# A change to a kernel

A Trainium2 kernel in raw Bass. Each change is traced through the code before it is run; then its result is given, and at the end why.

## The inputs

From the reference program:

~~~python
kernel_name = 'mk_macaron_d1_jaxref_r8_2928b3'
~~~

The reference program's inputs, by name, type and shape:

~~~text
L0_attn_hidden_states: float32 [8, 256, 128]
L0_attn_Wq: float32 [128, 128]
L0_attn_Wk: float32 [128, 128]
L0_attn_Wv: float32 [128, 128]
L0_attn_conv_q: float32 [128, 4]
L0_attn_conv_k: float32 [128, 4]
L0_attn_conv_v: float32 [128, 4]
L0_attn_Wb: float32 [128, 4]
L0_attn_fir_s: float32 [128, 3]
L0_attn_fir_m: float32 [128, 15]
L0_attn_fir_l: float32 [128, 64]
L0_attn_gW1: float32 [2688, 256]
L0_attn_gb1: float32 [256]
L0_attn_gW2: float32 [256, 20]
L0_attn_gb2: float32 [20]
L0_attn_log_tau: float32 [4]
L0_attn_eps_logit: float32 [4, 5]
L0_attn_norm_w: float32 [32]
L0_attn_Wo: float32 [128, 128]
L0_ffn_w1_w: float32 [512, 128]
L0_ffn_w1_s: float32 [512]
L0_ffn_w2_w: float32 [512, 128]
L0_ffn_w2_s: float32 [512]
L0_ffn_h1_w: float32 [512, 512]
L0_ffn_h1_s: float32 [512]
L0_ffn_h2_w: float32 [512, 512]
L0_ffn_h2_s: float32 [512]
L0_ffn_w3_w: float32 [128, 512]
L0_ffn_w3_s: float32 [128]
~~~

## The kernel

This version passes the check below. Parts that the changes do not touch are left out, as marked.

~~~python
from contextlib import ExitStack
import concourse.bass as bass
from concourse import mybir
ALU = mybir.AluOpType
ACT = mybir.ActivationFunctionType
AX_X = mybir.AxisListType.X
F32 = mybir.dt.float32
F32R = mybir.dt.float32r
B, L, D, H, P = 8, 256, 128, 4, 5
DH = D // H
HID = 512
KT = HID // 128
TILE = 512
NT = B * L // TILE
NCH = L // DH
TAPS = 4
PAD = 4
HIST, WIN = 64, 96
# ... lines 19 to 25 stand in the diff
    s += [("mean", f, 0), ("mean", f, 1)]
    s += [("turn", 2, 1)] if last else [("flag", f, 0), ("scan", f, 1)]
    s += [("var", f, 0), ("var", f, 1)]
    for a in range(0, NT, 2):
        b = a + 1
        more = a + 2 < NT
        if more and not last:
            s += [("up", f, a), ("flag", f, 1), ("up", f, b), ("in", f, a + 2), ("in", f, b + 2)]
# ... lines 34 to 52 left out
FIR_ORDER = (0, 1, 4, 5, 8, 9, 12, 13, 10, 11, 14, 15, 2, 3, 6, 7)
def sums(q):
    return [(k, 2, q) for k in ("r1", "r2", "r3")]
def att_steps():
    s = []
    for t in range(2):
        s += [("qkv", 2, t), ("mean", 2, t + 2), ("window", 2, 2 * t), ("window", 2, 2 * t + 1),
              ("var", 2, t + 2), ("sumsq", 2, t)]
# ... lines 61 to 90 stand in the diff
    return RING_A.get(kind, 0), RING_D.get(kind, 0)
def before(kinds, weight=lambda s: 1):
    out, n = {}, 0
    for s in STEPS:
        out[s] = n
# ... lines 96 to 98 left out
ANY = {s[0] for s in STEPS}
A_AT, _ = before(ANY, lambda s: ring_of(s)[0])
D_AT, _ = before(ANY, lambda s: ring_of(s)[1])
LAYERS = ("up", "hid1", "hid2")
SET_AT, _ = before(LAYERS)
USED_AT, _ = before(("hid1", "hid2", "down"))
USERS = [s for s in STEPS if s[0] in ("hid1", "hid2", "down")]
# ... lines 106 to 124 stand in the diff
    with ctx:
        def sb(name, shape, dt=F32, c=ctx):
            return c.enter_context(nc.sbuf_tensor(name, shape, dt))
        def sem(name):
            return ctx.enter_context(nc.semaphore(name))
        ps_a = [ctx.enter_context(nc.psum_tensor(f"ps_a{i}", [128, 512], F32)) for i in range(NRING)]
        ps_d = ctx.enter_context(nc.psum_tensor("ps_d", [128, NRING, 512], F32))
# ... lines 132 to 137 left out
        eye = sb("eye", [128, DH])
# ... lines 139 to 145 left out
        vec = sb("vec", [128, 56])
        ct = ExitStack()
        toep = sb("toep", [128, 2, H, WIN, 8], F32, ct)
        ct.close()
        wst_1 = sb("w_in1", [128, 6144])
# ... lines 151 to 164 left out
        arena = sb("arena", [128, ARENA], F32, c2)
        xnp = sb("xnp", [128, 2, B, PAD + L], F32R, c2)
        c2.close()
        c3 = ExitStack()
        acts.append(sb("acts1", [128, 3, 2, KT, TILE], F32R, c3))
        sb("small1", [128, AO["xt"] - AO["small"]], F32, c3)
        w_f.append(sb("w_f1", [128, 5632], F32R, c3))
        gbuf_1 = sb("gbuf1", [128, 4, TILE], F32, c3)
# ... lines 173 to 179 stand in the diff
        c3.close()
        def at(name, *shape):
            n = 1
            for s in shape:
                n *= s
            v = arena[:, AO[name]:AO[name] + n]
            if len(shape) == 1:
                return v
            names = "abcdef"[:len(shape)]
            return v.rearrange(f"p ({' '.join(names)}) -> p {' '.join(names)}", **dict(zip(names, shape)))
# ... lines 190 to 198 left out
        kq = at("kq", 2, 16, 128)
        kn = at("kn", 16, 128)
        vb = at("vb", 16, 128)
        vpad = at("vpad", B, HIST + L)
        vt = [at(f"vt{g}", 128, 32) for g in range(G)]
        alt = [at("alt", G, H, NCH, 3, DH)[:, 1 - g] for g in range(G)]
        xt = at("xt", G, H, NCH, DH)
# ... lines 206 to 219 stand in the diff
        o_sq = at("osq", DH, DH)
        o_c = at("oc", 2 * TILE)
        sm = at("small", 1536)
        qs = at("qs", 10, TILE)
        sq_p = at("sq", 2, DH, DH)
        lg = [at("lg", 2 * TILE), at("paths", G, P, 2 * TILE)[:, 1, 0]]
# ... lines 226 to 232 stand in the diff
        x_dram = d["x"].rearrange("(a j p) c -> a p j c", j=4, p=128)
        out_dram = out.rearrange("(a j p) c -> a p j c", j=4, p=128)
        tflat = toep[:, :, :, :, :].rearrange("p a h d x -> p (a h d x)")
        taps = tflat[:, 0:1536]
        proj = tflat[:, 1536:2048].rearrange("p (i n) -> p i n", i=4)
# ... lines 238 to 244 left out
        ms, var, rt, t2 = (sm[:, 704 + 32 * k:736 + 32 * k] for k in range(4))
# ... lines 246 to 248 left out
        def vc(name, i=0, n=1):
            return vec[:, V[name] + i:V[name] + i + n]
# ... lines 251 to 259 left out
        def x_ready(e, f, t):
            if f == 0:
                e.wait_ge(S["act_a"], A_AT[("in", 0, t)] + 1)
            elif f == 2:
                e.wait_ge(S["dve_d"], D_AT[("down", 0, t)] + 1)
            else:
                e.wait_ge(S["dve_d"], D_AT[("wo", 2, t)] + 1)
        def part_entry(e, f):
            if f == 2:
                e.wait_ge(S["dve_d"], D_AT[("down", 0, NT - 1)] + 1)
# ... lines 270 to 279 left out
        def load_weights(e, stage, first, second, rest):
            e.dma_start(stage[:, 0:512], d["w1"]).then_inc(first, 16)
            e.dma_start(stage[:, 512:1024], d["w2"]).then_inc(first, 16)
# ... lines 283 to 289 left out
                rows = bass.AP(d["fir"].tensor, d["fir"].offset + (4 * h + grp) * 384 * 8, [[24, WIN], [8, WIN], [1, 8]])
# ... lines 291 to 293 left out
        def _(e):
# ... lines 295 to 300 left out
            e.dma_start(taps, d["taps"].to_broadcast([128, 1536])).then_inc(S["ld_proj"], 16)
# ... lines 302 to 304 left out
            for pair in range(2):
                if pair:
                    e.wait_ge(S["pe_a"], A_AT[("gsum", 0, 0)] + 1)
                for h2 in range(2):
                    r = D + 128 * (2 * pair + h2)
                    src = bass.AP(d["gW1"].tensor, d["gW1"].offset + r * 2 * D,
                                  [[2 * D, 128], [HID * 2 * D, P], [1, 2 * D]])
                    e.dma_start(g_rows[:, h2], src).then_inc(S["ld_gate"], 16)
            e.wait_ge(S["conv_round"], 1)
            e.wait_ge(S["mask_done"], 1)
            load_toep(e, 0)
            load_toep(e, 1)
            e.wait_ge(S["pe_d"], D_AT[("gram", 2, 1)] + H)
# ... lines 318 to 324 stand in the diff
                e.dma_start(out_dram[t], store[t]).then_inc(S["st_out"], 16)
            e.wait_ge(S["st_out"], 16 * NT)
        @blk.gpsimd
        def _(e):
            step = [0]
            def own(ins):
                step[0] += 1
                ins.then_inc(S["pool_step"], 1)
                e.wait_ge(S["pool_step"], step[0])
            own(e.memset(vc("lneps"), LN_EPS))
            e.memset(vc("rt0"), 0.0).then_inc(S["eps_set"], 1)
# ... lines 336 to 341 left out
            e.tensor_tensor(cent_w[:, :], ident[:, :], mean_w[:, :], ALU.subtract).then_inc(S["consts"], 1)
# ... lines 343 to 347 left out
            for which, op in ((0, ALU.is_gt), (1, ALU.is_ge)):
                own(e.affine_select(out=mtmp[:, which], in_=mtmp[:, which], compare_op=op, fill=0.0,
                                    base=0, pattern=[[1, 128]], channel_multiplier=-1))
            for q in range(4):
# ... lines 352 to 357 stand in the diff
            own(e.memset(xnp[:, 0, :, 0:PAD].bitcast(F32), 0.0))
            e.memset(xnp[:, 1, :, 0:PAD].bitcast(F32), 0.0).then_inc(S["xn_pad"], 1)
            part_entry(e, 2)
            own(e.memset(vpad[:, :, 0:HIST], 0.0))
            e.memset(vec[:, 54:55], 0.0).then_inc(S["pad_zero"], 1)
            e.wait_ge(S["dve_xn"], VAR_AT[("var", 2, NT - 1)] + 1)
            own(e.memset(at("tinv0", DH * DH), 0.0))
            e.memset(at("tinv0", DH * DH)[:, 0:DH * DH:DH + 1], 1.0).then_inc(S["eye_done"], 1)
            e.wait_ge(S["pe_a"], A_AT[("qkv", 2, NT - 1)] + 4)
# ... lines 367 to 385 stand in the diff
            def own(ins):
                step[0] += 1
                ins.then_inc(S["act_step"], 1)
            def settle():
                e.wait_ge(S["act_step"], step[0])
            e.dma_start(vec[:, 0:NVEC], d["vec"]).then_inc(S["ld_vec"], 16)
            e.wait_ge(S["eps_set"], 1)
            own(e.activation(vc("rt0"), vc("lneps"), ACT.Abs_reciprocal_sqrt))
            def numbers():
# ... lines 395 to 398 left out
                own(e.activation(vc("eeps", 0, P), vc("epsl", 0, P), ACT.Exp, scale=-1.0))
                settle()
                e.activation(vc("lntau"), vc("etau"), ACT.Ln, bias=1.0).then_inc(S["vec_act"], 1)
            def squares(q):
                p, g = STATS[q]
                if q >= 2:
                    e.wait_ge(S["dve_stat"], q - 1)
                if p == 4:
# ... lines 407 to 413 stand in the diff
            def late(kind, i):
                if kind == "soft":
                    e.wait_ge(S["dve_sub"], i + 1)
                    e.activation(ex5[:, i], ex5[:, i], ACT.Exp).then_inc(S["act_exp"], 1)
                    preload(ACT.Gelu if i else ACT.Abs_reciprocal_sqrt)
                elif kind == "osq":
                    r = slice(HB * (i % 2), HB * (i % 2) + HB)
                    e.wait_ge(S["summed"], i if i else 1)
                    e.activation(o_sq[:, r], paths[0][:, i // 2, r], ACT.Square).then_inc(S["act_osq"], 1)
                elif kind == "rms":
                    e.wait_ge(S["dve_ms"], i + 1)
                    e.activation(rt, var, ACT.Abs_reciprocal_sqrt).then_inc(S["act_rms"], 1)
                    preload(ACT.Gelu if i else ACT.Sqrt)
            for s in STEPS:
                kind, f, i = s
                a, dd = A_AT[s], D_AT[s]
# ... lines 430 to 433 left out
                if kind == "in":
                    e.wait_ge(S["pe_a"], a + 1)
                    e.activation(tile(x_t, i), bank[:, :], ACT.Copy).then_inc(S["act_a"], 1)
# ... lines 437 to 439 left out
                elif kind == "gsum":
                    r = slice(64 * i, 64 * i + 64)
                    e.wait_ge(S["pe_a"], a + 1)
                    e.activation(gate_s[r, :], bank[r, 0:2 * D], ACT.Copy).then_inc(S["act_a"], 1)
                elif kind == "mean":
# ... lines 445 to 447 left out
                    e.wait_ge(S["pe_d"], dd + 1)
                    e.activation(lnb[f]["sq"][:, i % 2], ps_d[:, dd % NRING], ACT.Square).then_inc(S["act_sq"], 1)
# ... lines 450 to 459 left out
                elif kind == "up":
# ... lines 461 to 464 left out
                    for m in range(KT + 1):
                        if m < KT:
# ... lines 467 to 470 left out
                            e.activation(gbuf[f][:, gi % 4], ps_a[(a + m) % NRING][:, :], ACT.Silu,
                                         scale=vc("s1", m)).then_inc(S["act_a"], 1)
# ... lines 473 to 501 left out
                elif kind == "qkv":
# ... lines 503 to 507 left out
                    for w in range(4):
                        e.wait_ge(S["pe_a"], a + w + 1)
                        src = ps_a[(a + w) % NRING][:, :]
                        if w == 2:
                            e.activation(vpad[:, 2 * i:2 * i + 2, HIST:HIST + L],
                                         src.rearrange("p (b t) -> p b t", b=2), ACT.Silu).then_inc(S["act_a"], 1)
                        elif w == 3:
                            e.activation(qs[:, 4 + k2], src, ACT.Tanh, scale=0.5).then_inc(S["act_a"], 1)
                        else:
                            e.activation(qs[:, 2 * w + k2], src, ACT.Silu).then_inc(S["act_a"], 1)
                    e.wait_ge(S["act_a"], a + 2)
                    for w in range(2):
                        e.activation(qs[:, 6 + 2 * w + k2], qs[:, 2 * w + k2], ACT.Square).then_inc(S["act_ss"], 1)
                elif kind == "sumsq":
                    for w in range(2):
                        y = ny[:, 2 * w + i % 2]
                        e.wait_ge(S["pe_d"], dd + w + 1)
                        own(e.activation(y, ps_d[:, (dd + w) % NRING], ACT.Abs_reciprocal_sqrt, bias=vc("l2eps")))
                        settle()
                        e.activation(qs[:, 6 + 2 * w + i % 2], y, ACT.Square, scale=0.5 ** 0.5).then_inc(S["act_nt"], 1)
                elif kind in ("window", "token"):
                    e.wait_ge(S["pe_a"], a + 1)
                    if kind == "window":
                        e.activation(vt[i // 8][0:WIN, :, 4 * (i % 8):4 * (i % 8) + 4],
                                     bank[0:WIN, :].rearrange("p (w c) -> p c w", w=4), ACT.Copy
                                     ).then_inc(S["act_a"], 1)
                    else:
                        g, n = i % 4 // 2, 4 * (i % 2)
                        dst = (alt[g][:, :, n:n + 4, 2], vk[:, g, :, n:n + 4, 0], vk[:, g, :, n:n + 4, 1])[i // 4]
                        e.activation(dst.rearrange("p h n c -> p n h c"),
                                     bank[:, :].rearrange("p (n h c) -> p n h c", n=4, h=H), ACT.Copy
                                     ).then_inc(S["act_a"], 1)
                elif kind == "fir":
                    e.wait_ge(S["pe_a"], a + 1)
                    c = 8 * (i // 4) + 4 * (i % 2)
# ... lines 543 to 548 stand in the diff
                                 ).then_inc(S["act_a"], 1)
                elif kind == "bo":
                    e.wait_ge(S["pe_a"], a + 1)
                    e.activation(bo[:, i // 4, :, i % 4].rearrange("p n x c -> p n (x c)"),
                                 bank[:, :].rearrange("p (n c) -> p n c", n=NCH), ACT.Copy).then_inc(S["act_a"], 1)
                elif kind == "sq":
                    squares(i)
                    if i == LAST_STAT[0]:
# ... lines 557 to 563 stand in the diff
                    e.wait_ge(S["ld_h2"], 48)
                    e.activation(w_f[1][:, :], w_in[1][:, 0:5632], ACT.Copy).then_inc(S["w2_round"], 1)
                elif kind == "gate":
                    if i >= 2:
                        e.wait_ge(S["pe_a"], A_AT[("logit", 2, i - 2)] + 1)
                    for m in range(2):
                        e.wait_ge(S["pe_a"], a + m + 1)
                        e.activation(hid[i // 2][:, i % 2, m], ps_a[(a + m) % NRING][:, :], ACT.Gelu,
                                     bias=vc("gb1", m)).then_inc(S["act_a"], 1)
                    if i == 3:
                        preload(ACT.Silu)
                elif kind == "logit":
                    if i == 0:
                        e.wait_ge(S["nums"], 1)
                    if i == 2:
                        e.wait_ge(S["o_turned"], 1)
                    e.wait_ge(S["pe_a"], a + 1)
                    e.activation(tile(lg[i // 2], i % 2), bank[:, :], ACT.Identity, bias=vc("gbt"), scale=vc("itau")
                                 ).then_inc(S["act_a"], 1)
                    if i == 1:
                        preload(ACT.Exp)
                elif kind == "addmix":
                    e.wait_ge(S["pe_a"], a + 1)
                    src = bank[:, :].rearrange("p (t c) -> p t c", c=DH)
                    own(e.activation(paths[0][:, i, 0:HB], src, ACT.Copy))
                    e.activation(o_sq[:, 0:HB], src, ACT.Square).then_inc(S["act_a"], 1)
                elif kind in ("soft", "osq", "rms"):
                    late(kind, i)
                elif kind == "out":
                    e.wait_ge(S["pe_a"], a + 1)
                    e.activation(store[i], bank[:, :].rearrange("p (j c) -> p j c", j=4), ACT.Copy
                                 ).then_inc(S["act_a"], 1)
        @blk.tensor
        def _(e):
            def take_a(n):
                if n >= NRING:
                    e.wait_ge(S["act_a"], n - NRING + 1)
                return ps_a[n % NRING]
            def take_d(n):
                if n >= NRING:
                    e.wait_ge(S["dve_d"], n - NRING + 1)
                return ps_d[:, n % NRING]
# ... lines 606 to 620 left out
            def up(s, low):
# ... lines 622 to 627 left out
            def down(s, low):
# ... lines 629 to 652 left out
            def wo(i):
                e.wait_ge(S["o_turned"], i // 2 + 1)
                e.matmul(take_d(D_AT[("wo", 2, i)]), wo_w[:, :], tile(o_c, i % 2), start=True, stop=True).then_inc(S["pe_d"], 1)
            def sumsq(i):
# ... lines 657 to 661 left out
            for s in STEPS:
                kind, f, i = s
                a, dd = A_AT[s], D_AT[s]
# ... lines 665 to 721 left out
                elif kind in ("window", "token"):
# ... lines 723 to 726 left out
                    if kind == "window" and i % 4 == 0:
                        e.wait_ge(S["act_a"], A_AT[("qkv", 2, i // 4)] + 3)
# ... lines 729 to 736 left out
                    last.then_inc(S["pe_a"], 1)
                elif kind == "gram":
                    e.wait_ge(S["dve_nrm"], NT * (i + 1) // 2)
                    for h in range(H):
# ... lines 741 to 748 left out
                        last.then_inc(S["pe_d"], 1)
                elif kind == "fir":
                    grp, half = i // 4, i // 2 % 2
                    if i == FIR_ORDER[8 * half]:
                        e.wait_ge(S["act_a"], A_AT[("window", 2, 8 * half + 7)] + 1)
                    if i % 2 == 0:
                        e.wait_ge(S[f"ld_t{grp % 2}"], 64 * (3 - grp // 2 if half else 1 + grp // 2))
                    bank = take_a(a)
                    for c4 in range(4):
                        dl = 4 * (i % 2) + c4
                        for h in range(H):
                            last = e.matmul(bank[32 * h:32 * h + 32, WIN * c4:WIN * c4 + WIN],
# ... lines 761 to 770 stand in the diff
                            r = slice(32 * b, 32 * b + 32)
                            last = e.matmul(bank[r, 64 * n:64 * n + 64], xt[r, g, h, n],
                                            vk[r, g, h, n].rearrange("p x c -> p (x c)"), start=True, stop=True)
                    last.then_inc(S["pe_a"], 1)
                elif kind in ("aq", "bo"):
                    g, b = i // 4, i % 4
                    e.wait_ge(S["act_a"], A_AT[("yy", 2, 4 * g + 3)] + 1)
# ... lines 778 to 783 left out
                    last.then_inc(S["pe_d" if kind == "aq" else "pe_a"], 1)
                elif kind == "rec":
                    g, n = i // NCH, i % NCH
                    if n == 1:
                        e.wait_ge(S["dve_d"], D_AT[("aq", 2, 4 * g + 3)] + 1)
                    e.wait_ge(S["state"], (NCH - 1) * g + n)
                    bank = take_d(dd)
# ... lines 791 to 798 stand in the diff
                    for m in range(2):
                        c = slice(128 * m, 128 * m + 128)
                        bank = take_a(a + m)[:, :]
                        for n, (hw, hx) in enumerate(((0, 0), (0, 1), (1, 0))):
                            e.matmul(bank.rearrange("p (b t) -> p b t", b=2), gate_x[:, hw, c],
                                     xnp[:, hx, 2 * i:2 * i + 2, PAD:PAD + L], start=n == 0, stop=False)
                        e.matmul(bank, gate_s[:, c], tile(st_t, i), start=False, stop=True).then_inc(S["pe_a"], 1)
                elif kind == "logit":
# ... lines 807 to 809 left out
                    for m in range(2):
                        e.wait_ge(S["act_a"], A_AT[("gate", 2, i)] + m + 1)
                        last = e.matmul(bank, gate_2[:, m, :], hid[i // 2][:, i % 2, m], start=m == 0, stop=m == 1)
                    last.then_inc(S["pe_a"], 1)
                elif kind == "addmix":
# ... lines 815 to 818 left out
                    last.then_inc(S["pe_a"], 1)
                elif kind == "wo" and i < 2:
                    wo(i)
                elif kind == "out":
                    e.wait_ge(S["dve_d"], D_AT[("down", 1, i)] + 1)
# ... lines 824 to 826 left out
                    last.then_inc(S["pe_a"], 1)
        @blk.vector
        def _(e):
            step = [0]
            def own(ins):
                step[0] += 1
                ins.then_inc(S["dve_step"], 1)
            def settle():
                e.wait_ge(S["dve_step"], step[0])
            def numbers():
                e.wait_ge(S["vec_act"], 1)
                own(e.tensor_scalar(vc("mtau"), vc("ltau"), 0.0, 0.5, ALU.max, ALU.add))
                own(e.tensor_scalar(vc("epsd", 0, P), vc("eeps", 0, P), 1.0, 5.0, ALU.add, ALU.mult))
                settle()
                own(e.tensor_tensor(vc("mtau"), vc("mtau"), vc("lntau"), ALU.add))
# ... lines 842 to 872 left out
            def late(kind, i):
                if kind == "wo":
                    dd = D_AT[("wo", 2, i)]
                    e.wait_ge(S["pe_d"], dd + 1)
                    e.tensor_tensor(tile(x_t, i), tile(x_t, i), ps_d[:, dd % NRING], ALU.add).then_inc(S["dve_d"], 1)
# ... lines 878 to 900 left out
                elif kind == "mul":
                    g, r = i // 2, slice(HB * (i % 2), HB * (i % 2) + HB)
                    w = pr5[:, g, r].rearrange("p t c -> p c t").unsqueeze(3).to_broadcast([128, P, HB, DH])
                    if i == 0:
                        e.tensor_tensor(pall[:, :, g, r], pall[:, :, g, r], w, ALU.mult).then_inc(S["mixed"], 1)
                    else:
                        own(e.tensor_tensor(pall[:, :, g, r], pall[:, :, g, r], w, ALU.mult))
                elif kind == "add":
# ... lines 909 to 914 left out
                    e.tensor_tensor(paths[0][:, g, r], paths[0][:, g, r], paths[4][:, g, r], ALU.add
                                    ).then_inc(S["summed"], 1)
                elif kind == "rms":
                    if i == 0:
                        e.wait_ge(S["act_a"], A_AT[("addmix", 2, 0)] + 1)
                    e.wait_ge(S["act_osq"], (1, 3)[i])
                    own(e.tensor_reduce(ms, o_sq, AX_X, ALU.add))
                    settle()
                    e.tensor_scalar(var, ms, 1.0 / DH, RMS_EPS, ALU.mult, ALU.add).then_inc(S["dve_ms"], 1)
                elif kind == "scale":
# ... lines 925 to 930 left out
                    settle()
                    own(e.tensor_tensor(paths[0][:, i], paths[0][:, i], rt.unsqueeze(2).to_broadcast([128, DH, DH]),
                                        ALU.mult))
                    settle()
                    if i:
                        e.wait_ge(S["pe_d"], D_AT[("wo", 2, 1)] + 1)
                    e.transpose(o_c.rearrange("p (x t) -> p t x", t=DH), paths[0][:, i].rearrange("p t c -> p (t c)")
# ... lines 938 to 954 stand in the diff
                if s in ENTRY:
                    part_entry(e, ENTRY[s])
                if kind == "mean":
                    pass
                elif kind == "var":
# ... lines 960 to 966 left out
                    if s == ("var", 2, 0):
                        e.wait_ge(S["pe_a"], A_AT[("up", 0, NT - 1)] + KT)
                        e.wait_ge(S["pe_d"], D_AT[("up", 0, NT - 1)] + KT)
# ... lines 970 to 972 left out
                    else:
                        if i >= 2:
                            e.wait_ge(S["pe_d"], D_AT[("up", f, i - 2)] + KT)
# ... lines 976 to 978 left out
                    e.tensor_tensor(lo, u, hi.bitcast(F32), ALU.subtract).then_inc(S["dve_xn"], 1)
                elif kind == "up":
                    j = SET_AT[s]
                    set_free(e, j)
                    for m in range(KT + 1):
                        if m < KT:
                            e.wait_ge(S["pe_d"], dd + m + 1)
                            e.wait_ge(S["act_a"], a + m + 1)
                            if KT * j + m >= 2:
                                e.wait_ge(S["dve_lo"], KT * j + m - 1)
# ... lines 989 to 1007 left out
                elif kind in ("hid1", "hid2"):
                    j = SET_AT[s]
                    for m in range(KT):
                        e.wait_ge(S["act_a"], a + m + 1)
                        e.tensor_tensor(acts[f][:, j % 3, 1, m], gbuf[f][:, (KT * j + m) % 4],
                                        acts[f][:, j % 3, 0, m].bitcast(F32), ALU.subtract).then_inc(S["dve_lo"], 1)
# ... lines 1014 to 1018 left out
                elif kind == "down":
                    e.wait_ge(S["pe_d"], dd + 1)
                    if f == 1 and i >= 2:
                        e.wait_ge(S["pe_a"], A_AT[("out", 1, i - 2)] + 1)
                    e.scalar_tensor_tensor(out=fin[:, i % 2] if f == 1 else tile(x_t, i), in0=ps_d[:, dd % NRING],
                                           scalar=vc("s3h"), in1=tile(x_t, i), op0=ALU.mult, op1=ALU.add
                                           ).then_inc(S["dve_d"], 1)
                elif kind == "sumsq":
                    k2 = i % 2
                    e.wait_ge(S["act_a"], A_AT[("qkv", 2, i)] + 4)
# ... lines 1029 to 1034 left out
                    for w in range(2):
                        src, t, y = qs[:, 2 * w + k2], qs[:, 6 + 2 * w + k2], ny[:, 2 * w + k2]
                        e.wait_ge(S["act_nt"], 2 * i + w + 1)
                        refine(ps_d[:, (dd + w) % NRING], t, y, src, src, L2_EPS,
                               [chunked(kq[:, 1] if w == 0 else kn, i)[:, b] for b in range(2)],
                               lambda ap: [plain(ap)[:, b] for b in range(2)], 1, dd + w + 1)
                    settle()
                    e.tensor_tensor(chunked(kq[:, 0], i), chunked(kn, i), plain(qs[:, 4 + k2]), ALU.mult
                                    ).then_inc(S["dve_nrm"], 1)
# ... lines 1044 to 1072 stand in the diff
                                vpad[:, 4 * i:4 * i + 4, HIST:HIST + L].rearrange("p b (w t) -> p t b w", t=DH)
# ... lines 1074 to 1090 stand in the diff
                    parts = slice(0, 2 if n < NCH - 1 else 1)
                    e.tensor_tensor(bo[:, g, n, :, parts], bo[:, g, n, :, parts], ps_d[:, dd % NRING, 0:256].rearrange(
# ... lines 1093 to 1099 stand in the diff
                                bo[:, i, :, :, 0].rearrange("p n b t -> p t b n")).then_inc(S["path3"], 1)
                elif kind in ("r1", "r2", "r3"):
                    p, g = STATS[i]
# ... lines 1103 to 1126 stand in the diff
                    late(kind, i)
                elif kind == "wo" and i < 2:
                    late(kind, i)
_OUT = (B * L, D)
def lay_out(x):
# ... lines 1132 to 1135 left out
    fir = np.zeros((D, 128, 3), np.float32)
# ... lines 1137 to 1143 left out
    vec = [cols("L0_ffn_w1_s"), cols("L0_ffn_w2_s"), cols("L0_ffn_h1_s"), cols("L0_ffn_h2_s"), cols("L0_ffn_w3_s"),
# ... lines 1145 to 1166 left out
~~~

## The check

Each version is built for the chip and then run in the instruction-level simulator with its race detector on. The run must end, and the outputs must be finite and agree with the reference within bounds. A version can fail by a data race, a semaphore race, a deadlock, NaN or inf, wrong values, a read of memory that it has not written, or a refusal by the build. The simulator fills memory that was never written with NaN and refuses most reads of bytes that still belong to an earlier tile. The race detector takes semaphore waits and drains, with what follows from them, as order. Queue order serves between TensorE's matmuls and transposes, except in the row-tile case below; on another engine it does not order a compute instruction's write after an earlier compute instruction's read, whatever the distance. It also counts as data races, when nothing orders them, two engines on one PSUM bank and 32-partition quadrant, reads included; two matmuls from different row tiles of one tiling mode into one bank and quadrant; and two Pool instructions in which different Q7 cores both read or both write the same 16 partitions, the cores being counted from each operand's start partition. A wait on an engine's compute instruction covers its earlier compute instructions. Most reads of SBUF or PSUM bytes last written under another tensor's name are refused, padding included.

## Change 1, to the kernel above

~~~diff
--- before.py
+++ after.py
@@ -19,7 +19,7 @@
 LN_EPS, L2_EPS, RMS_EPS = 1e-5, 1e-6, 1e-5
 HB, G = DH // 2, 2
 NRING = 4
-SPLIT = 4
+SOLVED = (4, 6, 9, 12, HB - 1)
 def ffn_steps(f):
     last = f == 1
     s = [] if last else [("in", f, 0), ("in", f, 1), ("scan", f, 0)]
@@ -61,30 +61,31 @@
     s += [("qkv", 2, 2), ("window", 2, 4), ("window", 2, 5), ("sumsq", 2, 2), ("qkv", 2, 3), ("gram", 2, 0), ("lmat", 2, 0),
           ("window", 2, 6), ("window", 2, 7), ("solve", 2, 0), ("sumsq", 2, 3)]
     fir = [("fir", 2, i) for i in FIR_ORDER]
-    s += fir[0:4] + [("gram", 2, 1), ("lmat", 2, 1), ("solve", 2, 2), ("xt", 2, 0)]
-    s += [("token", 2, i) for i in (0, 1, 4, 5, 8, 9, 2, 3, 6, 7, 10, 11)]
-    s += [("window", 2, i) for i in range(8, 16)] + fir[4:12]
-    s += [("yy", 2, k) for k in range(4)] + [("turn4", 2, 0), ("turn4", 2, 1), ("sq", 2, 0), ("sq", 2, 1)] + sums(0)
-    s += [("aq", 2, 0), ("r1", 2, 1), ("aq", 2, 1), ("r2", 2, 1), ("aq", 2, 2), ("r3", 2, 1), ("aq", 2, 3), ("sq", 2, 2),
-          ("bo", 2, 0), ("bo", 2, 1), ("sq", 2, 3), ("bo", 2, 2), ("bo", 2, 3)] + sums(2) + [("r1", 2, 3), ("first", 2, 0)]
-    beside = {1: [fir[12], ("r2", 2, 3)], 2: [fir[13], ("r3", 2, 3), ("sq", 2, 4)], 3: [fir[14], ("r1", 2, 4)],
-              4: [fir[15], ("numbers", 2, 0)], 5: [("r2", 2, 4)], 6: [("r3", 2, 4)], 7: []}
+    s += fir[0:4] + [("solve", 2, 1), ("gram", 2, 1), ("lmat", 2, 1)]
+    s += [("token", 2, i) for i in (0, 1, 4, 5, 8, 9)] + [("zz", 2, k) for k in range(4)]
+    s += [("turn4", 2, 0)] + [("ww", 2, k) for k in range(4)] + [("turn4", 2, 1), ("r1", 2, 0), ("numbers", 2, 0)]
+    s += [("yy", 2, k) for k in range(4)] + [("token", 2, 10), ("token", 2, 11), ("r2", 2, 0)]
+    s += [("aq", 2, k) for k in range(4)] + [("bo", 2, k) for k in range(4)] + [("first", 2, 0)]
+    beside = {1: [("token", 2, 2), ("token", 2, 3)], 2: [("token", 2, 6), ("token", 2, 7), ("xt", 2, 1)],
+              3: [("window", 2, i) for i in range(8, 12)], 4: [("window", 2, i) for i in range(12, 16)] + [("sq", 2, 0)],
+              5: [fir[4], ("r3", 2, 0)], 6: [fir[5], ("sq", 2, 1), ("r1", 2, 1)], 7: [fir[6], ("r2", 2, 1)]}
     for n in range(1, NCH):
         s += [("rec", 2, n)] + beside[n]
-    s += [("turn3", 2, 0), ("sq", 2, 5), ("xt", 2, 1)] + [("yy", 2, k) for k in range(4, 8)] + sums(5) + [("turn", 2, 0)]
-    s += [("sq", 2, 6), ("sq", 2, 7), ("aq", 2, 4), ("aq", 2, 5), ("gate", 2, 0), ("gate", 2, 1)] + sums(6) + sums(7)
-    s += [("aq", 2, 6), ("aq", 2, 7), ("sq", 2, 8), ("logit", 2, 0), ("logit", 2, 1), ("r1", 2, 8), ("r2", 2, 8)]
-    s += [("bo", 2, b) for b in range(4, 8)]
+    s += [("turn3", 2, 0), fir[7], ("sq", 2, 2), ("r3", 2, 1)] + [("zz", 2, k) for k in range(4, 8)] + sums(2)
+    s += [("sq", 2, 3), ("ww", 2, 4), ("ww", 2, 5), ("ww", 2, 6), ("ww", 2, 7)] + [("yy", 2, k) for k in range(4, 8)] + sums(3)
+    s += [("sq", 2, 4)] + fir[8:10] + sums(4) + [("sq", 2, 5)] + [("bo", 2, k) for k in range(4, 8)] + sums(5) + fir[10:16]
+    s += [("turn", 2, 0)] + [("aq", 2, k) for k in range(4, 8)]
     half = [None] + [("rec", 2, NCH + n) for n in range(1, NCH)]
-    s += [("lturn", 2, 0), ("soft", 2, 0), ("round", 2, 0), ("r3", 2, 8), ("prob", 2, 0), ("mul", 2, 0), ("first", 2, 1),
-          half[1], ("addmix", 2, 0), ("mul", 2, 1), half[2], ("add", 2, 1), ("osq", 2, 1), half[3], ("rms", 2, 0),
-          half[4], ("scale", 2, 0), half[5], ("wo", 2, 0), half[6], ("wo", 2, 1), half[7], ("turn3", 2, 1), ("sq", 2, 9)]
-    s += sums(9)
+    s += [("first", 2, 1), ("gate", 2, 0), ("sq", 2, 6), half[1], ("gate", 2, 1), ("r1", 2, 6), half[2], ("sq", 2, 7), ("r2", 2, 6),
+          ("logit", 2, 0), ("r3", 2, 6), half[3], ("logit", 2, 1)] + sums(7) + [("sq", 2, 8), ("lturn", 2, 0), ("soft", 2, 0)]
+    s += [half[4], ("round", 2, 0), ("r1", 2, 8), ("prob", 2, 0), ("mul", 2, 0), half[5], ("mul", 2, 1), ("addmix", 2, 0),
+          ("add", 2, 1), ("osq", 2, 1), half[6], ("r2", 2, 8), ("rms", 2, 0), half[7], ("r3", 2, 8), ("scale", 2, 0),
+          ("turn3", 2, 1), ("wo", 2, 0), ("wo", 2, 1), ("sq", 2, 9)] + sums(9)
     return s
 STEPS = ffn_steps(0) + att_steps() + ffn_steps(1)
 RING_A = {"in": 1, "flag": 1, "gsum": 1, "up": KT, "hid1": KT, "hid2": KT, "out": 1, "qkv": 4, "window": 1, "token": 1, "fir": 1,
-          "yy": 1, "bo": 1, "gate": 2, "logit": 1, "addmix": 1}
-RING_D = {"mean": 1, "var": 1, "up": KT, "down": 1, "sumsq": 2, "gram": H, "aq": 1, "rec": 1,
+          "zz": 1, "yy": 1, "bo": 1, "gate": 2, "logit": 1, "addmix": 1}
+RING_D = {"mean": 1, "var": 1, "up": KT, "down": 1, "sumsq": 2, "gram": H, "ww": 1, "aq": 1, "rec": 1,
           "wo": 1}
 def ring_of(step):
     kind, _, i = step
@@ -106,19 +107,20 @@
 NORM_AT, _ = before(("mean",))
 VAR_AT, _ = before(("var",))
 UP_AT, _ = before(("up",))
-STATS = ((4, 0), (0, 0), (1, 0), (2, 0), (4, 1), (3, 0), (0, 1), (1, 1), (2, 1), (3, 1))
+STATS = ((4, 0), (4, 1), (0, 0), (1, 0), (2, 0), (3, 0), (0, 1), (1, 1), (2, 1), (3, 1))
 LAST_STAT = (5, 9)
 FILL = {("up", 1, 1): [("lturn", 1)], ("up", 1, 2): [("soft", 1)], ("hid1", 0, 0): [("prob", 1)], ("hid1", 0, 1): [("mul", 2)],
         ("hid1", 0, 3): [("mul", 3)], ("hid1", 1, 0): [("add", 2)], ("hid1", 1, 1): [("osq", 2), ("add", 3)],
         ("hid1", 1, 3): [("osq", 3), ("rms", 1)], ("hid2", 0, 1): [("scale", 1)], ("hid2", 1, 1): [("wo", 2), ("wo", 3)]}
 V = dict(s1=0, s2=4, g1=8, g2=12, s3=16, norm=17, ltau=18, gb2=19, gb1=20, epsl=22,
          atau=28, gbt=28, etau=29, eeps=30, lntau=35, s3h=36, itau=37, eps=38, rest=43, l2eps=44, lneps=45, rmseps=46,
-         mtau=47, rt0=55, epsd=48)
+         mtau=47, rt0=55, epsd=48, top=27)
 NVEC = 27
 ARENA = 38912
 AO = dict(qs=0, ny=8960, kn=16384, vb=18432, kq=20480, ln=30208, vpad=34816,
-          vk=0, bo=0, yu=4096, lmat0=32768, tinv0=33792, lmat1=6144, tinv1=7168, ssb=22016, alt=8192, vt0=24576, vt1=16384, aq1=19968, xt=14336, paths=24576,
-          sq=36864, st=34816, stt=4096, hid=6144, hid0=16384, lg=18432, pl=4096, small=12288,
+          vk=0, bo=0, yu=4096, lmat0=32768, tinv0=33792, lmat1=6144, tinv1=7168, ssb0=14336, ssb1=6144, alt=8192,
+          vt0=24576, vt1=16384, aq=20480, xt=14336, paths=24576,
+          sq=35840, st0=37888, st1=34816, stt=4096, hid=6144, hid0=14336, lg=0, pl=4096, small=12288,
           osq=23552, oc=36864)
 def program(nc, d, out):
     ctx = ExitStack()
@@ -173,7 +175,7 @@
         sb("gap2", [128, 512], F32, c3)
         hbuf_1 = sb("hbuf1", [128, 2, TILE], F32, c3)
         fin = sb("fin", [128, 2, TILE], F32, c3)
-        sb("paths1", [128, AO["st"] - AO["paths"]], F32, c3)
+        sb("paths1", [128, AO["vpad"] - AO["paths"]], F32, c3)
         xn_1 = sb("xn1", [128, 2, 2, TILE], F32R, c3)
         iobuf_1 = sb("iobuf1", [128, 3, 4, 128], F32, c3)
         xn_f.append(xn_1)
@@ -206,14 +208,15 @@
         vk = at("vk", G, H, NCH, 2, DH)
         yu = at("yu", G, H, NCH, 2 * DH)
         bo = at("bo", G, NCH, 4, 2, DH)
-        s_sb = at("ssb", G, 4, DH)
-        aqs = (at("alt", G * H * NCH, 3, DH)[:, :, 0].rearrange("p (b n x) t -> p b n x t", b=4, n=NCH),
-               at("aq1", 4, NCH, 2, DH))
+        s_sb = [at(f"ssb{g}", 4, DH) for g in range(G)]
+        aqs = at("aq", 4, NCH, 2, DH)
         lmat, tinv = ([at(f"{name}{g}", DH, DH) for g in range(G)] for name in ("lmat", "tinv"))
-        tmp_d, tmp_p = (at("xt", G, DH * DH)[:, g, 0:256] for g in range(G))
+        lblk, tblk = ([arena[:, AO[f"{name}{g}"]:AO[f"{name}{g}"] + 2 * HB * (DH + 1)].rearrange("p (a x) -> p a x", a=2)
+                       [:, :, 0:HB * DH].rearrange("p a (i c) -> p a i c", c=DH) for g in range(G)] for name in ("lmat", "tinv"))
+        tmp_d, tmp_p = (at("xt", G, DH * DH)[:, g, 0:128] for g in range(G))
         pall = at("paths", G, P, DH, DH)[:, ::-1].rearrange("p g a t c -> p a g t c")
         paths = [pall[:, p] for p in range(P)]
-        st = at("st", G, DH, 32)
+        st = [at(f"st{g}", DH, 32) for g in range(G)]
         st_t = at("stt", B * L)
         hid = [at("hid0", 2, 2, TILE), at("hid", 2, 2, TILE)]
         pl = [at("pl", DH, 32), at("osq", DH, 32)]
@@ -226,7 +229,7 @@
         names = ("ld_x ld_x2 ld_up ld_hid ld_vec ld_proj ld_gate ld_late ld_w2 ld_t0 ld_t1 st_out "
                  "consts eps_set mask_done ld_h1 low_seen up_round h1_round hid_round w2_round conv_round vec_act "
                  "pe_a act_a pe_d dve_d dve_lo act_hi act_sq act_t dve_xn xn_pad pad_zero "
-                 "act_ss act_nt dve_nrm eye_done l_turned pool_inv inv_done path4 state act_l nums summed act_osq "
+                 "act_ss act_nt dve_nrm eye_done l_turned cut pool_inv inv_done path4 state act_l nums summed act_osq "
                  "st_zero act_stat dve_stat act_norm path3 st_turned ld_h2 act_exp dve_sub mixed dve_ms act_rms "
                  "o_turned dve_step act_step pool_step").split()
         S = {n: sem(n) for n in names}
@@ -318,7 +321,7 @@
             for grp, last_use in ((2, 1), (3, 5), (0, 11), (1, 15)):
                 e.wait_ge(S["pe_a"], A_AT[("fir", 2, last_use)] + 1)
                 load_toep(e, grp)
-            e.wait_ge(S["pe_a"], A_AT[("logit", 2, 1)] + 1)
+            e.wait_ge(S["pe_a"], A_AT[("fir", 2, FIR_ORDER[15])] + 1)
             load_weights(e, w_in[1], S["ld_w2"], S["ld_h2"], S["ld_h2"])
             for t in range(NT):
                 e.wait_ge(S["act_a"], A_AT[("out", 1, t)] + 1)
@@ -352,6 +355,9 @@
                 own(e.tensor_copy(mask[32 * q:32 * q + 32], mtmp[32 * q:32 * q + 32, :, 32 * q:32 * q + 32]))
                 own(e.tensor_copy(eye[32 * q:32 * q + 32], ident[32 * q:32 * q + 32, 32 * q:32 * q + 32]))
             own(e.tensor_copy(pick[:, 16:20], head_w[:, 0:128:32]))
+            own(e.memset(vc("top"), 0.0))
+            for q in range(4):
+                own(e.memset(vec[32 * q:32 * q + HB, V["top"]:V["top"] + 1], 1.0))
             e.tensor_scalar(pick[:, 16:19], pick[:, 16:19], 1.0 / DH, None, ALU.mult).then_inc(S["mask_done"], 1)
             e.wait_ge(S["pe_a"], A_AT[("up", 0, NT - 1)] + KT)
             e.wait_ge(S["pe_d"], D_AT[("up", 0, NT - 1)] + KT)
@@ -367,19 +373,22 @@
             own(e.memset(at("tinv1", DH * DH), 0.0))
             own(e.memset(at("tinv1", DH * DH)[:, 0:DH * DH:DH + 1], 1.0))
             e.wait_ge(S["l_turned"], 1)
-            e.wait_ge(S["inv_done"], 1)
-            for j in range(DH - 1):
-                k = DH - 1 - j
-                shape = [128, k, j + 1]
-                sub = tinv[1][:, j + 1:DH, 0:j + 1]
-                prod = tmp_p[:, 0:k * (j + 1)].rearrange("p (i c) -> p i c", i=k)
-                own(e.tensor_tensor(prod, lmat[1][:, j + 1:DH, j:j + 1].to_broadcast(shape),
-                                    tinv[1][:, j:j + 1, 0:j + 1].to_broadcast(shape), ALU.mult))
+            e.memset(alt[0][:, :, :, 0, 0:HB], 0.0).then_inc(S["cut"], 1)
+            own(e.memset(st[0][:, :, 4 * P:32], 0.0))
+            e.wait_ge(S["l_turned"], 2)
+            for j in range(HB - 1):
+                k = HB - 1 - j
+                shape = [128, 2, k, j + 1]
+                sub = tblk[1][:, :, j + 1:HB, 0:j + 1]
+                prod = tmp_p[:, 0:2 * k * (j + 1)].rearrange("p (a i c) -> p a i c", a=2, i=k)
+                own(e.tensor_tensor(prod, lblk[1][:, :, j + 1:HB, j:j + 1].to_broadcast(shape),
+                                    tblk[1][:, :, j:j + 1, 0:j + 1].to_broadcast(shape), ALU.mult))
                 own(e.tensor_tensor(sub, sub, prod, ALU.subtract))
             e.memset(vec[:, 53:54], 0.0).then_inc(S["pool_inv"], 1)
+            e.memset(alt[1][:, :, :, 0, 0:HB], 0.0).then_inc(S["cut"], 1)
             e.wait_ge(S["path4"], G)
             e.wait_ge(S["pe_a"], A_AT[("window", 2, 15)] + 1)
-            e.memset(st[:, :, :, 4 * P:32], 0.0).then_inc(S["st_zero"], 1)
+            e.memset(st[1][:, :, 4 * P:32], 0.0).then_inc(S["st_zero"], 1)
         @blk.scalar
         def _(e):
             step = [0]
@@ -407,7 +416,9 @@
                     e.wait_ge(S["path4"], G)
                 if p == 3:
                     e.wait_ge(S["path3"], g + 1)
-                e.activation(sq_p[:, q % 2], paths[p][:, g], ACT.Square).then_inc(S["act_stat"], 1)
+                if p < 3:
+                    e.wait_ge(S["act_a"], A_AT[("fir", 2, FIR_ORDER[8 * g + 7])] + 1)
+                e.activation(sq_p[:, (q + 1) % 2], paths[p][:, g], ACT.Square).then_inc(S["act_stat"], 1)
             def preload(table):
                 settle()
                 own(e.activation(vc("rt0"), vc("lneps"), table))
@@ -543,6 +554,10 @@
                     dst = pall[:, 0:3, i // 2 % 2, :, c:c + 4][:, :, ::-1, :]
                     e.activation(dst, bank[:, 0:384].rearrange("p (c t f) -> p f t c", c=4, t=DH), ACT.Copy
                                  ).then_inc(S["act_a"], 1)
+                elif kind == "zz":
+                    e.wait_ge(S["pe_a"], a + 1)
+                    e.activation(yu[:, i // 4, i % 4].rearrange("p n c -> p (n c)"), bank[:, :], ACT.Identity,
+                                 scale=vc("top")).then_inc(S["act_a"], 1)
                 elif kind == "yy":
                     e.wait_ge(S["pe_a"], a + 1)
                     e.activation(yu[:, i // 4, i % 4].rearrange("p n c -> p (n c)"), bank[:, :], ACT.Copy
@@ -557,7 +572,7 @@
                         preload(ACT.Sqrt)
                 elif kind == "turn":
                     e.wait_ge(S["dve_stat"], LAST_STAT[i] + 1)
-                    e.activation(st[:, i, :, 3:4 * P:4], st[:, i, :, 1:4 * P:4], ACT.Sqrt).then_inc(S["act_norm"], 1)
+                    e.activation(st[i][:, :, 3:4 * P:4], st[i][:, :, 1:4 * P:4], ACT.Sqrt).then_inc(S["act_norm"], 1)
                     preload(ACT.Abs_reciprocal_sqrt if i else ACT.Gelu)
                 elif kind == "round":
                     e.wait_ge(S["ld_w2"], 32)
@@ -761,10 +776,24 @@
                                             vt[half][0:WIN, DH * h + 8 * grp + dl, :], toep[0:WIN, grp % 2, h, :, dl],
                                             start=True, stop=True)
                     last.then_inc(S["pe_a"], 1)
-                elif kind == "yy":
+                elif kind == "ww":
                     g, h = i // 4, i % 4
-                    e.wait_ge(S["inv_done"], g + 1)
-                    e.wait_ge(S["act_a"], A_AT[("token", 2, 11)] + 1)
+                    e.wait_ge(S["cut"], g + 1)
+                    e.wait_ge(S["act_a"], A_AT[("zz", 2, i)] + 1)
+                    bank = take_d(dd)
+                    for n in range(NCH):
+                        for b in range(4):
+                            r = slice(32 * b, 32 * b + 32)
+                            last = e.matmul(bank[r, 64 * n:64 * n + 64], alt[g][r, h, n, 0], yu[r, g, h, n],
+                                            start=True, stop=True)
+                    last.then_inc(S["pe_d"], 1)
+                elif kind in ("zz", "yy"):
+                    g, h = i // 4, i % 4
+                    if kind == "zz":
+                        e.wait_ge(S["inv_done"], g + 1)
+                        e.wait_ge(S["act_a"], A_AT[("token", 2, (9, 7)[g])] + 1)
+                    else:
+                        e.wait_ge(S["dve_d"], D_AT[("ww", 2, i)] + 1)
                     bank = take_a(a)
                     for n in range(NCH):
                         for b in range(4):
@@ -791,8 +820,8 @@
                     for b in range(4):
                         for h in range(H):
                             r = slice(32 * h, 32 * h + 32)
-                            last = e.matmul(bank[r, 64 * b:64 * b + 64].rearrange("p (x t) -> p x t", x=2), s_sb[r, g, b],
-                                            aqs[g][r, b, n], start=True, stop=True)
+                            last = e.matmul(bank[r, 64 * b:64 * b + 64].rearrange("p (x t) -> p x t", x=2), s_sb[g][r, b],
+                                            aqs[r, b, n], start=True, stop=True)
                     last.then_inc(S["pe_d"], 1)
                 elif kind == "gate":
                     e.wait_ge(S["st_turned"], i // 2 + 1)
@@ -938,17 +967,19 @@
                                 ).then_inc(S["o_turned"], 1)
             def substitute(first, last):
                 for j in range(first, last):
-                    k = DH - 1 - j
-                    shape = [128, k, j + 1]
-                    sub = tinv[0][:, j + 1:DH, 0:j + 1]
-                    prod = tmp_d[:, 0:k * (j + 1)].rearrange("p (i c) -> p i c", i=k)
-                    settle()
-                    own(e.tensor_tensor(prod, lmat[0][:, j + 1:DH, j:j + 1].to_broadcast(shape),
-                                        tinv[0][:, j:j + 1, 0:j + 1].to_broadcast(shape), ALU.mult))
+                    k = HB - 1 - j
+                    shape = [128, 2, k, j + 1]
+                    sub = tblk[0][:, :, j + 1:HB, 0:j + 1]
+                    prod = tmp_d[:, 0:2 * k * (j + 1)].rearrange("p (a i c) -> p a i c", a=2, i=k)
+                    settle()
+                    own(e.tensor_tensor(prod, lblk[0][:, :, j + 1:HB, j:j + 1].to_broadcast(shape),
+                                        tblk[0][:, :, j:j + 1, 0:j + 1].to_broadcast(shape), ALU.mult))
                     settle()
                     own(e.tensor_tensor(sub, sub, prod, ALU.subtract))
-                if last == DH - 1:
-                    settle()
+            def turn_inverse(i):
+                settle()
+                e.transpose(xt[:, i].rearrange("p h n t -> p t (h n)"), tinv[i].rearrange("p i j -> p (i j)")
+                            ).then_inc(S["inv_done"], 1)
             for s in STEPS:
                 kind, f, i = s
                 a, dd = A_AT[s], D_AT[s]
@@ -1044,29 +1075,30 @@
                 elif kind == "gram":
                     mk = mask[:, 1].unsqueeze(1).to_broadcast([128, NCH, DH])
                     for h in range(H):
+                        if i and h == H - 1:
+                            turn_inverse(0)
                         e.wait_ge(S["act_l"], H * i + h + 1)
                         e.tensor_tensor(alt[i][:, h, :, 1], ps_d[:, (dd + h) % NRING].rearrange(
                             "p (n a t) -> p n a t", n=NCH, a=2)[:, :, 1], mk, ALU.mult).then_inc(S["dve_d"], 1)
-                        if i:
-                            substitute(SPLIT + h, SPLIT + h + 1)
+                        if i and h < H - 1:
+                            substitute(SOLVED[h + 1], SOLVED[h + 2])
                 elif kind == "lmat":
-                    turned = e.transpose(lmat[i].rearrange("p i j -> p (i j)"),
-                                         alt[i][:, :, :, 0, :].rearrange("p h n t -> p t (h n)"))
-                    if i:
-                        turned.then_inc(S["l_turned"], 1)
-                    else:
-                        own(turned)
+                    e.transpose(lmat[i].rearrange("p i j -> p (i j)"),
+                                alt[i][:, :, :, 0, :].rearrange("p h n t -> p t (h n)")).then_inc(S["l_turned"], 1)
                 elif kind == "solve":
                     if i == 0:
                         e.wait_ge(S["eye_done"], 1)
-                        substitute(0, SPLIT)
+                        e.wait_ge(S["l_turned"], 1)
+                        substitute(0, SOLVED[0])
                     else:
-                        substitute(SPLIT + H, DH - 1)
+                        substitute(SOLVED[0], SOLVED[1])
                 elif kind == "xt":
-                    if i:
-                        e.wait_ge(S["pool_inv"], 1)
-                    e.transpose(xt[:, i].rearrange("p h n t -> p t (h n)"), tinv[i].rearrange("p i j -> p (i j)")
-                                ).then_inc(S["inv_done"], 1)
+                    e.wait_ge(S["pool_inv"], 1)
+                    turn_inverse(i)
+                elif kind == "ww":
+                    v = vk[:, i // 4, i % 4].rearrange("p n x c -> p (n x c)")
+                    e.wait_ge(S["pe_d"], dd + 1)
+                    e.tensor_tensor(v, v, ps_d[:, dd % NRING], ALU.subtract).then_inc(S["dve_d"], 1)
                 elif kind == "turn4":
                     e.wait_ge(S["inv_done"], 1)
                     e.transpose(paths[4][:, i].rearrange("p t c -> p (t c)"),
@@ -1074,17 +1106,15 @@
                                 ).then_inc(S["path4"], 1)
                 elif kind == "aq":
                     g, b = i // 4, i % 4
-                    if i == 0:
-                        e.wait_ge(S["l_turned"], 1)
                     e.wait_ge(S["pe_d"], dd + 1)
                     src = ps_d[:, dd % NRING].rearrange("p (n x t) -> p n x t", n=NCH, x=2)[:, 1:NCH]
-                    own(e.tensor_tensor(aqs[g][:, b, 1:NCH, 1], eye[:, :].unsqueeze(1).to_broadcast([128, NCH - 1, DH]),
+                    own(e.tensor_tensor(aqs[:, b, 1:NCH, 1], eye[:, :].unsqueeze(1).to_broadcast([128, NCH - 1, DH]),
                                         src[:, :, 1], ALU.subtract))
-                    e.tensor_tensor(aqs[g][:, b, 1:NCH, 0], kq[:, 1, NCH * g + 1:NCH * g + NCH, 32 * b:32 * b + 32],
+                    e.tensor_tensor(aqs[:, b, 1:NCH, 0], kq[:, 1, NCH * g + 1:NCH * g + NCH, 32 * b:32 * b + 32],
                                     src[:, :, 0], ALU.subtract).then_inc(S["dve_d"], 1)
                 elif kind == "first":
                     e.wait_ge(S["act_a"], A_AT[("bo", 2, 4 * i + 3)] + 1)
-                    e.transpose(s_sb[:, i].rearrange("p b c -> p (b c)"), bo[:, i, 0, :, 1]).then_inc(S["state"], 1)
+                    e.transpose(s_sb[i].rearrange("p b c -> p (b c)"), bo[:, i, 0, :, 1]).then_inc(S["state"], 1)
                 elif kind == "rec":
                     g, n = i // NCH, i % NCH
                     e.wait_ge(S["pe_d"], dd + 1)
@@ -1093,7 +1123,7 @@
                         "p (b x c) -> p b x c", b=4, x=2)[:, :, parts], ALU.add).then_inc(S["dve_d"], 1)
                     if n < NCH - 1:
                         e.wait_ge(S["dve_d"], dd + 1)
-                        e.transpose(s_sb[:, g].rearrange("p b c -> p (b c)"), bo[:, g, n, :, 1]).then_inc(S["state"], 1)
+                        e.transpose(s_sb[g].rearrange("p b c -> p (b c)"), bo[:, g, n, :, 1]).then_inc(S["state"], 1)
                 elif kind == "turn3":
                     e.wait_ge(S["dve_d"], dd)
                     e.transpose(paths[3][:, i].rearrange("p t c -> p (t c)"),
@@ -1103,24 +1133,24 @@
                     if p < 3 and kind == "r1":
                         e.wait_ge(S["act_a"], A_AT[("fir", 2, FIR_ORDER[8 * g + 7])] + 1)
                     elif kind == "r1":
-                        if i == 0:
-                            e.wait_ge(S["pe_a"], A_AT[("window", 2, 15)] + 1)
                         e.wait_ge(S["path4" if p == 4 else "path3"], g + 1)
+                    if g and kind == "r1":
+                        e.wait_ge(S["pe_a"], A_AT[("window", 2, 15)] + 1)
                     if kind == "r1":
-                        own(e.tensor_reduce(st[:, g, :, 4 * p], paths[p][:, g], AX_X, ALU.add))
+                        own(e.tensor_reduce(st[g][:, :, 4 * p], paths[p][:, g], AX_X, ALU.add))
                     elif kind == "r2":
-                        own(e.tensor_reduce(st[:, g, :, 4 * p + 2], paths[p][:, g], AX_X, ALU.add,
+                        own(e.tensor_reduce(st[g][:, :, 4 * p + 2], paths[p][:, g], AX_X, ALU.add,
                                             apply_absolute_value=True))
                     else:
                         e.wait_ge(S["act_stat"], i + 1)
-                        e.tensor_reduce(st[:, g, :, 4 * p + 1], sq_p[:, i % 2], AX_X, ALU.add
+                        e.tensor_reduce(st[g][:, :, 4 * p + 1], sq_p[:, (i + 1) % 2], AX_X, ALU.add
                                         ).then_inc(S["dve_stat"], 1)
                 elif kind == "turn":
                     e.wait_ge(S["st_zero"], 1)
                     e.wait_ge(S["act_norm"], i + 1)
                     settle()
                     e.transpose(tile2(st_t, i).rearrange("p (x t) -> p t x", t=DH),
-                                st[:, i].rearrange("p t c -> p (t c)")).then_inc(S["st_turned"], 1)
+                                st[i].rearrange("p t c -> p (t c)")).then_inc(S["st_turned"], 1)
                 elif kind == "numbers":
                     numbers()
                 elif kind in ("lturn", "soft", "prob", "mul", "add", "rms", "scale"):
~~~

### Trace

1. Hunks in order.
 - `SPLIT` becomes `SOLVED`. Attention steps are reordered, with new `zz` and `ww`.
 - Rings: `zz` takes one A bank, `ww` one D bank.
 - `STATS` is permuted, and `vec` column 27 becomes `top`.
 - Arena moves: ssb0 14336, ssb1 6144, aq 20480, sq 35840, st0 37888, st1 34816, hid0 14336, lg 0.
 - `paths1` is sized from `vpad`. Views `lblk`/`tblk` appear, and `tmp_*` shrink to 128.
 - Semaphore `cut` is added, and the SP weight load waits on the last fir.
 - Pool writes `top`, zeroes half of alt slot 0, and solves 16-row blocks.
 - ACT: fir wait in `squares`, flipped `sq_p` parity, `zz` copy.
 - PE: `ww`, `zz`. DVE: block `substitute`, `turn_inverse`, `ww` subtract, one `aqs`, split `st`.

2. Block views. `lblk` takes 2*16*33 = 1056 elements as two runs of 528. Run 1 starts at 528 = 16*32+16, which is row 16, column 16. The farthest used element is 528+15*32+15 = 1023, inside the 1024 matrix. Operands are the partition plus (a, i, c), three free dims, as in the existing `[128, P, HB, DH]` multiply. The product needs 2*(15-j)*(j+1), at most 2*64 = 128, exactly `tmp`.

3. Is every column solved for g=0? `solve 0` does j 0..3, `solve 1` does 4..5. Gram 1 does 6..8 at h=0, 9..11 at h=1 and 12..14 at h=2. At h=3 `turn_inverse(0)` comes first. `HB-1` is 15, so all are done. It calls `settle()` before writing xt[0] over `tmp_d` at 14336, which closes that overlap. Pool runs j 0..14 with every operation owned.

4. Is the algebra still the inverse? `lmat` is the 32x32 block transpose of alt slot 0, so alt[s][t] = L[t][s], and `ww` with it as lhsT gives L z. Z is the block-diagonal solve scaled by `top`, one on rows 0..15 of each quadrant. Output rows t<16 vanish because Pool zeroed `alt[..., 0, 0:HB]`. So v2 becomes v2 - L21 T11 v1, and `yy` applies T again. The off-diagonal part of tinv keeps its memset zero. That is forward block substitution.

5. Who writes `top` before ACT reads it? Pool owns all five memsets before the `mask_done` increment. SP waits `mask_done` before `load_toep`; PE fir waits `ld_t`; ACT fir waits `pe_a`, and fir[0:4] precede `zz`. Ordered. The DMA fills columns 0..26 only.

6. Semaphores of the solve. `lmat 0` raises `l_turned` to 1 and `lmat 1` to 2. Pool waits 1 before cutting alt[0], so the transpose has read slot 0. It waits 2 before using lmat1, and cuts alt[1] after that. PE `ww` waits `cut` 1 or 2. `inv_done` is 1 from gram 1 and 2 from `xt 1`, which waits `pool_inv`. The removed `own(turned)` is replaced by `e.wait_ge(S["l_turned"], 1)` in solve 0. Nothing here waits on a later step.

7. `zz` data. For g=0 it waits token 9, the last of 0,1,4,5,8,9. For g=1 it waits token 7, and 10, 11, 2, 3, 6 all precede it. Reading yu[1] bytes too early? ACT writes 6144..8192 over lmat1/tinv1 only after `inv_done` 2, hence after Pool and the DVE transpose. DVE subtracts from vk after `pe_d` of `ww`, behind `zz` on PE; `yy` waits that `dve_d`. The matmuls use row tile b and output quadrant b, so no two row tiles share a quadrant.

8. `aqs` at 20480..22528 overlays kq[0]. Token 10 and 11 come before aq 0, and DVE writes only after `pe_d` of aq. Tokens 2, 3, 6, 7 follow. Which source they read stands in left-out lines; by role slot 2 of alt and vk[0] would not need kq[0], but this is not printed. The g=1 writes follow DVE's wait on rec 7 of g=0, so the shared buffer is free.

9. State buffers. ssb0 at 14336 lies in xt[0]. `first 0` waits ACT's bo 3, behind PE's bo and yy. ssb1 at 6144 lies in yu[1] h=0. The aq 4..7 matmuls now follow bo, but DVE passes `pe_d` of aq 7 before `first 1`. hid0 at 14336 covers ssb0 and xt[1]; ACT writes it after gate matmuls that follow rec 7 and yy 7 on PE.

10. The paths view. `at(...)[:, ::-1]` reverses G, so paths[*][0] is 29696..34816 and paths[*][1] is 24576..29696. Does `turn4` now destroy vt0 (24576..28672) before fir[4:8]? paths[4][0] is 33792 and paths[4][1] is 28672, both clear of it. fir half 1 writes 24576..27648 after all half-0 matmuls. tinv0 at 33792 is protected by `inv_done` 1.

11. Does `sq_p` at 35840..37888 meet vpad (34816..37376)? sq 0 uses half 1 at 36864. It waits `path4` 2, and ACT has already passed window 15. st1 at 34816 gets its first write behind `e.wait_ge(S["pe_a"], A_AT[("window", 2, 15)] + 1)`, and Pool's memset waits for it too. st0 ends at 38912 = ARENA, clear of vpad. vt1 over kn/vb: windows 8..15 follow every token.

12. `sq_p` reuse: sq q waits `dve_stat` q-1. r3 runs 0..9 in order, and r3 q-2 stands before sq q each time (r3 6 precedes sq 8, r3 7 precedes sq 9). sq 8 uses 36864, the o_c bytes; r3 8 precedes `scale 0`, whose `settle()` comes before the transpose into o_c. sq 9 uses 35840, clear of o_c. xn1 is rewritten by var 1 only after turn 1, whose `act_norm` follows `dve_stat` 10. `LAST_STAT` 5 is (3,0), the final g=0 statistic.

13. lg[0] at 0..1024 overlays bo[0]. ACT passed `path3` 1 in sq 5 before logit 0, so turn3 has read it. `round` writes w_f1 from 14336 over hid0; ACT has waited on logit 1's matmul by then. SP loads w_in1 over toep after fir 7, the last in `FIR_ORDER`. Any other late tenant of tflat would be in left-out lines.

14. Rings and remaining order. turn3 waits `dve_d` at its own count, which includes rec 7 both times. PE's `take_d` waits are met by DVE `ww` increments in step order. DVE `numbers` waits `vec_act`; where ACT calls its half is left out, so an early move could stall only if that call is tied to a later step.

15. Weighing: no printed line yields a fault. The riskiest new access is `sq_p`/`st[1]` over vpad, closed by the window-15 and `path4` waits; next is `aqs` over kq[0]. Residual doubt sits in the unseen ACT `numbers` call and token sources. The forecast is that the version passes.

Verdict before the run: it passes the check (chance of passing: 77 in 100).

### Result

The version passed the check. It also gave the right result on a Trainium2 chip.

## Why change 1 passed

A near version failed with a data race:

~~~text
RaceCondition: Single-core race (core 0)
WRITE(w_in1) without proper synchronization with prior op READ(toep) which is PE instruction #2576, but this WRITE is only synchronized with PE instructions through #2575. The current op is SDMA packets on HWDGE queue of SP (qSPDynamicHW) engines 0,1,2,3,4,5,6,7,8,9,10,11,12,13,14,15 (#42 on engine 0).
Prior Instruction I-4771 :  PE Matmult wait:S[act_a]>=141 out=[dt.float32@ps_a0_set:[[512, 32], [1, 96]]] in=[dt.float32@toep_set+4:[[6144, 96], [8, 96]], dt.float32@arena_set+16512:[[38912, 96], [1, 32]]] start_tensor_calc=True stop_tensor_calc=True tile_size=(128, 32) tile_position=(0, 0) 
[cut]
~~~

From that version to this one:

~~~diff
--- before.py
+++ after.py
@@ -74,12 +74,12 @@
     s += [("turn3", 2, 0), fir[7], ("sq", 2, 2), ("r3", 2, 1)] + [("zz", 2, k) for k in range(4, 8)] + sums(2)
     s += [("sq", 2, 3), ("ww", 2, 4), ("ww", 2, 5), ("ww", 2, 6), ("ww", 2, 7)] + [("yy", 2, k) for k in range(4, 8)] + sums(3)
-    s += [("sq", 2, 4)] + fir[8:10] + sums(4) + [("sq", 2, 5)] + [("bo", 2, k) for k in range(4, 8)] + sums(5) + fir[10:12]
+    s += [("sq", 2, 4)] + fir[8:10] + sums(4) + [("sq", 2, 5)] + [("bo", 2, k) for k in range(4, 8)] + sums(5) + fir[10:16]
     s += [("turn", 2, 0)] + [("aq", 2, k) for k in range(4, 8)]
     half = [None] + [("rec", 2, NCH + n) for n in range(1, NCH)]
-    s += [("first", 2, 1), ("gate", 2, 0), half[1], ("gate", 2, 1), half[2], ("logit", 2, 0), half[3], fir[12], ("logit", 2, 1),
-          fir[13], ("lturn", 2, 0), ("soft", 2, 0)] + fir[14:16] + [("sq", 2, 6), ("sq", 2, 7), half[4], ("round", 2, 0),
-          ("prob", 2, 0), ("mul", 2, 0), half[5], ("mul", 2, 1), ("addmix", 2, 0), ("add", 2, 1), ("osq", 2, 1), half[6]]
-    s += sums(6) + [("rms", 2, 0), half[7], ("sq", 2, 8)] + sums(7) + [("scale", 2, 0), ("turn3", 2, 1), ("wo", 2, 0), ("wo", 2, 1)]
-    s += [("sq", 2, 9)] + sums(8) + sums(9)
+    s += [("first", 2, 1), ("gate", 2, 0), ("sq", 2, 6), half[1], ("gate", 2, 1), ("r1", 2, 6), half[2], ("sq", 2, 7), ("r2", 2, 6),
+          ("logit", 2, 0), ("r3", 2, 6), half[3], ("logit", 2, 1)] + sums(7) + [("sq", 2, 8), ("lturn", 2, 0), ("soft", 2, 0)]
+    s += [half[4], ("round", 2, 0), ("r1", 2, 8), ("prob", 2, 0), ("mul", 2, 0), half[5], ("mul", 2, 1), ("addmix", 2, 0),
+          ("add", 2, 1), ("osq", 2, 1), half[6], ("r2", 2, 8), ("rms", 2, 0), half[7], ("r3", 2, 8), ("scale", 2, 0),
+          ("turn3", 2, 1), ("wo", 2, 0), ("wo", 2, 1), ("sq", 2, 9)] + sums(9)
     return s
 STEPS = ffn_steps(0) + att_steps() + ffn_steps(1)
@@ -322,5 +322,5 @@
                 e.wait_ge(S["pe_a"], A_AT[("fir", 2, last_use)] + 1)
                 load_toep(e, grp)
-            e.wait_ge(S["pe_a"], A_AT[("logit", 2, 1)] + 1)
+            e.wait_ge(S["pe_a"], A_AT[("fir", 2, FIR_ORDER[15])] + 1)
             load_weights(e, w_in[1], S["ld_w2"], S["ld_h2"], S["ld_h2"])
             for t in range(NT):
~~~

The place most likely to break is the overlay of `w_in1` on `toep`. `toep` is closed with `ct.close()` before `w_in1` is allocated, and both take 6144 floats per partition. SP's `load_weights` may therefore start only after the last fir matmul.

Change 1 puts `fir[10:16]` before `turn 0` and makes SP wait on `A_AT[("fir", 2, FIR_ORDER[15])] + 1`. `FIR_ORDER[15]` is 7, the last fir step, and a wait on it covers PE's earlier instructions.

The near version kept the wait on `("logit", 2, 1)` but had `fir[13]` and `fir[14:16]` after that step. Its message shows this: the write was ordered through PE #2575, while matmul #2576 still read `toep`. The operands identify the step. `toep_set+4` gives `dl` 4. `arena_set+16512` is 128 past `vt1` at 16384, which is row 4, so h=0 and grp=0. That is fir 3, `FIR_ORDER[13]`, the first PE step after logit 1.

The deciding rule comes from the message and the check: memory that one engine's DMA overwrites under another name, after another engine's matmuls read it, needs a wait that covers its last reader. The DMA page says an engine's semaphore wait happens on the issuing sequencer before dispatch, so here only SP's waits order the DMA after PE's reads. The old kernel had all fir steps ahead of logit 1.

The trace in hindsight. The forecast was right. Step 13 decided it: SP loads `w_in1` after fir 7, the last entry of `FIR_ORDER`. That is the line the near version's race turns on, though the closing step ranked `sq_p`/`st[1]` and `aqs` as riskier.

The recount agrees: columns 0..14 all solved, a largest product of 128, `sq_p` at 35840..37888, and `st0` ending at 38912.

Step 8 guessed the token sources by role, step 13 left other tenants of `tflat` open, and step 14 left ACT's call of `numbers` open. All rest on left-out lines. The pass shows that none of them fails in the simulator, and the chip gave the right result.

To carry over. When steps are reordered around a DMA that overwrites a buffer reused under another name, check that its wait covers the last reader in the new order. A wait tied to another step, as to `logit` here, stops protecting once a reader moves behind that step.
